# A change to a kernel

A Trainium2 kernel in Tile. Each change is traced through the code before it is run; then its result is given, and at the end why.

## The inputs

From the reference program:

~~~python
kernel_name = 'mk_decoder_preln_d2_seqx_r8_2ca469'
~~~

The reference program's inputs, by name, type and shape:

~~~text
x: float32 [8, 256, 256]
ctx_2048: float32 [8, 64, 256]
mask_BxSx4224_bf0: bool [8, 256, 528]
L0_attn_wq: float32 [256, 256]
L0_attn_bq: float32 [256]
L0_attn_wk: float32 [256, 256]
L0_attn_bk: float32 [256]
L0_attn_wv: float32 [256, 256]
L0_attn_bv: float32 [256]
L0_attn_wo: float32 [256, 256]
L0_attn_bo: float32 [256]
L0_xattn_wq: float32 [256, 256]
L0_xattn_wk: float32 [256, 256]
L0_xattn_wv: float32 [256, 256]
L0_xattn_wo: float32 [256, 256]
L0_ffn_router_weight: float32 [8, 256]
L0_ffn_w_in: float32 [8, 1024, 256]
L0_ffn_w_out: float32 [8, 256, 512]
L0_ffn_bias: float32 [256]
L1_attn_Wq: float32 [16, 256, 16]
L1_attn_bq: float32 [16, 16]
L1_attn_Wk: float32 [4, 256, 16]
L1_attn_bk: float32 [4, 16]
L1_attn_Wv: float32 [4, 256, 16]
L1_attn_bv: float32 [4, 16]
L1_xattn_Wq: float32 [256, 256]
L1_xattn_bq: float32 [256]
L1_xattn_Wkv: float32 [256, 512]
L1_xattn_bkv: float32 [512]
L1_xattn_Wp: float32 [256, 256]
L1_xattn_bp: float32 [256]
L1_ffn_w_router: float32 [256, 16]
L1_ffn_we1: float32 [16, 256, 128]
L1_ffn_we3: float32 [16, 256, 128]
L1_ffn_we2: float32 [16, 128, 256]
L1_ffn_ws1: float32 [256, 512]
L1_ffn_ws3: float32 [256, 512]
L1_ffn_ws2: float32 [512, 256]
~~~

## The kernel

This version passes the check below. Parts that the changes do not touch are left out, as marked.

~~~python
from contextlib import ExitStack
import numpy as np
import concourse.bass as bass
import concourse.tile as tile
from concourse import mybir
from concourse._compat import with_exitstack
from concourse.masks import make_causal_mask, make_identity
F32 = mybir.dt.float32
F32R = mybir.dt.float32r
BF16 = mybir.dt.bfloat16
F16 = mybir.dt.float16
U32 = mybir.dt.uint32
I32 = mybir.dt.int32
U16 = mybir.dt.uint16
U8 = mybir.dt.uint8
AF = mybir.ActivationFunctionType
ALU = mybir.AluOpType
AX = mybir.AxisListType
PSUM = bass.MemoryType.PSUM
DRAM = bass.MemoryType.DRAM
P = 128
B, S, D = 8, 256, 256
M = 64
H, HD = 16, 16
GQ = 4
G = 4
GT = B * S // G
NT = GT // P
BG = B // G
KD = D // P
E0, K0, H0 = 8, 2, 512
E1, K1, H1, HS1 = 16, 4, 128, 512
EPS = 1e-5
MASKED = -1e30
ROUND = 1.5 * 2.0**23
TWO_1024 = float(np.array([1024, 1024], np.float16).view(np.float32)[0])
LN255 = float(np.log(255.0))
LN_UP = float(np.log(16384.0))
PAIRS = ((0, 0), (0, 1), (1, 0))
VP = 3 * HD + 1
@with_exitstack
def decoder(ctx: ExitStack, tc: tile.TileContext, t: dict, out: bass.AP):
    nc = tc.nc
    const = ctx.enter_context(tc.tile_pool(name="const", bufs=1))
    raws = ctx.enter_context(tc.tile_pool(name="weights", bufs=2))
    xp = ctx.enter_context(tc.tile_pool(name="resid", bufs=1))
    shared = ctx.enter_context(tc.tile_pool(name="shared", bufs=2))
    small = ctx.enter_context(tc.tile_pool(name="small", bufs=4))
    dram_rows = ctx.enter_context(tc.tile_pool(name="rows", bufs=1, space=DRAM))
    dram = ctx.enter_context(tc.tile_pool(name="scratch", bufs=2, space=DRAM))
    split_pool = ctx.enter_context(ExitStack())
    ws = [None]
    def open_split(name, bufs):
        ws[0] = split_pool.enter_context(tc.tile_pool(name=f"split_{name}", bufs=bufs))
# ... lines 55 to 57 left out
    def open_psum(phase, name, same=(), **banks):
        of_tag.clear()
        for tag, bufs in banks.items():
            psum[tag] = phase.enter_context(
                tc.tile_pool(name=f"ps_{tag}_{name}", bufs=bufs, space=PSUM)
            )
        of_tag.update({tag: "mm" for tag in same})
    def in_psum(tag, shape, name, dtype=F32):
        tag = of_tag.get(tag, tag)
        return psum[tag].tile(shape, dtype, tag=tag, name=name)
    def bank(tag):
        return psum["sc"].tile([P, 512], F32, tag="sc", name=f"sc_{tag}")
    def turned(shape, name, dtype=F32):
        return in_psum("tp", shape, name, dtype)
    def product(shape, name):
        return in_psum("mm", shape, name)
    flip = [0]
    def evacuate(dst, src):
        flip[0] ^= 1
        if flip[0]:
            nc.vector.tensor_copy(dst, src)
        else:
            nc.scalar.copy(dst, src)
# ... lines 81 to 83 left out
    for g in range(G):
        xg = xp.tile([P, NT, D], F32, tag=f"x{g}", name=f"x{g}")
        nc.sync.dma_start(xg, x_tok[g])
        xs.append(xg)
    def load_rows(dst, src):
        n = src.shape[-1]
        view = dst.rearrange("p (k n) -> p k n", n=n)
        nc.sync.dma_start(view, src.rearrange("(k p) n -> p k n", p=P))
        return view
    def load_row(name, src):
        row = const.tile([P, src.shape[-1]], F32, tag=name, name=name)
        nc.sync.dma_start(row, src.partition_broadcast(P))
        return row
    def load_cols(name, src):
        cols = const.tile(list(src.shape), F32, tag=name, name=name)
        nc.sync.dma_start(cols, src)
        return cols
    def high(dst, src, scale=1.0, bias=None):
        if bias is not None:
            nc.scalar.activation(dst, src, AF.Identity, bias=bias, scale=float(scale))
        elif scale != 1.0:
            nc.scalar.mul(dst, src, float(scale))
        else:
            nc.scalar.copy(dst, src)
    def low(dst, src, h, scale=1.0, bias=None):
        h = h.bitcast(F32)
        if bias is not None:
            assert scale == 1.0
            nc.vector.scalar_tensor_tensor(dst, src, bias, h, ALU.add, ALU.subtract)
        elif scale != 1.0:
            nc.vector.scalar_tensor_tensor(dst, src, float(scale), h, ALU.mult, ALU.subtract)
        else:
            nc.vector.tensor_tensor(dst, src, h, ALU.subtract)
    def load_split(name, src, scale=1.0):
        n = src.shape[-1]
        raw = raws.tile([P, KD, n], F32, tag="raw", name=f"raw_{name}", bufs=2)
        nc.sync.dma_start(raw, src.rearrange("(k p) n -> p k n", p=P))
        h = ws[0].tile([P, KD, n], F32R, tag="ws", name=f"{name}_h")
        l = ws[0].tile([P, KD, n], F32R, tag="ws", name=f"{name}_l")
        high(h, raw, scale)
        low(l, raw, h, scale)
        return h, l
# ... lines 126 to 133 left out
    ident = const.tile([P, P], F32, tag="ident", name="ident")
    make_identity(nc, ident)
    causal = raws.tile([P, P], F32, tag="raw", name="causal", bufs=2)
    make_causal_mask(nc, causal, MASKED)
    ident4 = const.tile([P, 4, P], BF16, tag="ident4", name="ident4")
    nc.gpsimd.tensor_copy(ident4, ident.unsqueeze(1).to_broadcast([P, 4, P]))
    ident_bf = ident4[:, 0]
    causal4 = const.tile([P, 4, P], BF16, tag="causal4", name="causal4")
    nc.gpsimd.tensor_copy(causal4, causal.unsqueeze(1).to_broadcast([P, 4, P]))
    causal_bf = causal4[:, 0]
    ones = const.tile([P, P], BF16, tag="ones", name="ones")
    nc.vector.memset(ones, 1.0)
    earlier = const.tile([P, P], BF16, tag="earlier", name="earlier")
    nc.vector.tensor_scalar(earlier, causal, MASKED / 2, None, ALU.is_le)
    blank = const.tile([P, 2, D + 4], F32, tag="blank", name="blank")
    nc.vector.memset(blank.bitcast(I32), 1 << 20)
    nc.gpsimd.memset(blank[:, :, :D], 0.0)
    minus_half = const.tile([P, NT], F32, tag="minus_half", name="minus_half")
    nc.gpsimd.memset(minus_half, -0.5)
    pos_i = const.tile([P, S], I32, tag="pos_i", name="pos_i")
    nc.gpsimd.iota(pos_i, pattern=[[1, S]], base=0, channel_multiplier=0)
    pos = const.tile([P, S], F32, tag="pos", name="pos")
    nc.vector.tensor_copy(pos, pos_i)
    region = const.tile([P, E1], F32, tag="region", name="region")
    nc.vector.tensor_scalar(region, pos[:, :E1], float(B * S), None, ALU.mult)
    def load_context(pool, name):
        kv = pool.tile([M, B, D], F32, tag="ctx_kv", name=f"ctx_kv_{name}", bufs=1)
        nc.sync.dma_start(kv, t["ctx"].rearrange("b m d -> m b d"))
        ct = pool.tile([P, KD, B * M], F32, tag="ctx_t", name=f"ctx_t_{name}", bufs=1)
        for k in range(KD):
            tp = turned([P, B, M], f"ctx_t_{name}{k}")
            for b in range(B):
                nc.tensor.transpose(tp[:, b, :], kv[:, b, k * P : (k + 1) * P], ident[:M, :M])
            evacuate(ct[:, k, :], tp.rearrange("p b m -> p (b m)"))
        return kv, ct
    def norm_pairs(first, n_tiles, name, rows=None):
        name = f"{name}_{first}"
        g, at = divmod(first, NT)
        xg = xs[g][:, at : at + n_tiles, :]
        stats = small.tile([P, NT, 6], F32, tag="stats", name=f"stats_{name}")
        mv = small.tile([P, NT, 2], F32, tag="mv", name=f"mv_{name}")
        for n in range(n_tiles):
            nc.vector.bn_stats(stats[:, n, :], xg[:, n, :])
            nc.vector.bn_aggr(mv[:, n, :], stats[:, n, :])
        rstd = small.tile([P, NT], F32, tag="rstd", name=f"rstd_{name}")
        some = slice(0, n_tiles)
        nc.gpsimd.tensor_scalar(rstd[:, some], mv[:, some, 1], EPS, None, ALU.add)
        nc.gpsimd.tensor_tensor(rstd[:, some], rstd[:, some], minus_half[:, some], ALU.pow)
        for n in range(0, n_tiles, 2):
            if rows is None:
                xn = shared.tile([P, 2, D], F32, tag="xn", name=f"xn_{name}{n}")
            else:
                xn = rows[:, n : n + 2, :D]
            tp = turned([P, KD, 2, P], f"tpx_{name}{n}")
            for i in range(2):
                nc.vector.tensor_scalar(
                    xn[:, i, :], xg[:, n + i, :], mv[:, n + i, 0:1], rstd[:, n + i : n + i + 1],
                    ALU.subtract, ALU.mult,
                )
                for k in range(KD):
                    nc.tensor.transpose(tp[:, k, i, :], xn[:, i, k * P : (k + 1) * P], ident)
            yield n, tp.rearrange("p k i q -> p k (i q)")
    def normalised2(first, n_tiles, name, pool, bufs=2, rows=None, tag="x"):
        shape = [P, KD, n_tiles * P]
        xh = pool.tile(shape, F32R, tag=f"{tag}h", name=f"xh_{name}{first}", bufs=bufs)
        xl = pool.tile(shape, F32R, tag=f"{tag}l", name=f"xl_{name}{first}", bufs=bufs)
        for n, tp in norm_pairs(first, n_tiles, name, rows):
            cols = slice(n * P, (n + 2) * P)
            high(xh[:, :, cols], tp)
            low(xl[:, :, cols], tp, xh[:, :, cols])
        return xh, xl
    def project2(ps, lhs, rhs, lcols, rcols, ks=range(KD)):
        ks = list(ks)
        for k in ks:
            for i, (a, b) in enumerate(PAIRS):
                nc.tensor.matmul(
                    ps, lhs[a][:, k, lcols], rhs[b][:, k, rcols],
                    start=(k == ks[0] and i == 0), stop=(k == ks[-1] and i == 2),
                )
    def add_row(g, row):
        for n in range(NT):
            nc.gpsimd.tensor_tensor(xs[g][:, n, :], xs[g][:, n, :], row, ALU.add)
    def per_head(ap):
        return ap.unsqueeze(2).to_broadcast([P, H, HD])
    def tile_cols(n):
        return slice(n * P, (n + 1) * P)
    def advance(stream):
        if stream is not None:
            next(stream, None)
    def finish_stream(stream):
        if stream is not None:
            for _ in stream:
                pass
    STACKED = ((0, 0, 0, 1, 1, 2), (0, 1, 2, 0, 1, 0))
    ALIBI_ROW = 6 * HD
    SOON = 200
    RING = 3
    def stacked(st, parts, heads, b, which):
        rows = parts.rearrange("c (d h) s -> (c d) h s", h=heads)
# ... lines 233 to 243 left out
    def split_heads(work, name, g, x2, w2, bias, chunks, rows, q):
        scr = dram.tile([3, chunks * rows, GT], BF16, tag=f"scr_{q}", name=f"scr{q}_{name}{g}")
        for c in range(chunks):
            ps = product([P, GT], f"qk{q}_{name}{g}{c}")
            project2(ps[:rows], w2, x2, slice(c * rows, (c + 1) * rows), slice(None))
            three = work.tile([P, 3, GT], BF16, tag="three", name=f"three{q}_{name}{g}{c}", bufs=2)
            f = work.tile([P, GT], F32, tag="qkf", name=f"qkf{q}_{name}{g}{c}", bufs=2)
# ... lines 251 to 262 left out
    def split_values(work, name, g, x2, w2, row, heads):
        v = work.tile([P, NT, heads, VP], BF16, tag="v3", name=f"v3_{name}{g}", bufs=3)
# ... lines 265 to 267 left out
        for n in range(0, NT, per):
# ... lines 269 to 271 left out
            f = work.tile([P, per, heads, HD], F32, tag="vf", name=f"vf_{name}{g}{n}", bufs=2)
# ... lines 273 to 283 left out
    def attention(name, work, ring, top_row, ahead, kv_head, finish, each_slot=None):
        HU = 4
        NU = H // HU
        qk, values, nms, es, ets, os = {}, {}, {}, {}, {}, {}
        def prepare(g):
            x = yield from ahead(g, qk)
            values[g] = x
        def load(s):
            g, b = divmod(s, BG)
            while g not in qk:
                wanted[0] = max(wanted[0], g)
                next(every)
            scr_q, scr_k, k_heads = qk[g]
            stacked(ring[s % RING][0], scr_q, H, b, 0)
            stacked(ring[s % RING][1], scr_k, k_heads, b, 1)
        def maxima(s, c):
            tag = f"{name}{s}{c}"
            qst, kst = ring[s % RING]
            if c == 0:
                nms[s] = work.tile([P, 2, H], F32, tag="nm", name=f"nm_{tag}", bufs=3)
            nm = nms[s]
            def head(ps, h, qi, first):
                nc.tensor.matmul(
                    ps, qst[:top_row, h, qi * P : (qi + 1) * P],
                    kst[:top_row, kv_head(h), : (qi + 1) * P], start=first, stop=False,
                )
# ... lines 310 to 323 left out
        def shift(s):
            tag = f"{name}{s}"
            nm = nms.pop(s)
            parts = work.tile([P, 2, 2, H], BF16, tag="nmp", name=f"nmp_{tag}", bufs=2)
# ... lines 328 to 336 left out
            rows = work.tile([2 * H, 2, P], BF16, tag="nmr", name=f"nmr_{tag}", bufs=2)
# ... lines 338 to 341 left out
        def weights(s, c):
            tag = f"{name}{s}{c}"
            qst, kst = ring[s % RING]
            e = work.tile([P, 3, 512], F32, tag="e", name=f"e_{tag}", bufs=2)
            def head(ps, h, ki, first):
                nc.tensor.matmul(
                    ps, kst[: top_row + 2, kv_head(h), ki * P : (ki + 1) * P],
                    qst[: top_row + 2, h, ki * P :], start=first, stop=False,
                )
# ... lines 351 to 363 left out
            et = work.tile([P, 2, 3, 512], F16, tag="et", name=f"et_{tag}", bufs=3)
# ... lines 365 to 368 left out
        def outputs(s, c):
# ... lines 370 to 386 left out
            if c == 0:
                os[s] = work.tile([P, 2, H, HD], F32, tag="o", name=f"o_{tag}", bufs=2)
            a = work.tile([P, 2, HU, VP], F32, tag="avs", name=f"avs_{tag}", bufs=2)
            nc.scalar.copy(a, av)
            rz = small.tile([P, 2, HU], F32, tag="rz8", name=f"rz_{tag}")
# ... lines 392 to 399 left out
        def all_prepared():
            for g in range(G):
                while wanted[0] < g:
                    yield
                yield from prepare(g)
# ... lines 405 to 408 left out
        LAG = NU + 2
        AHEAD = 3
        def of(i):
            return units[i] if 0 <= i < len(units) else None
# ... lines 413 to 432 left out
    def turned_parts(name, o):
        flat = o.rearrange("p h d -> p (h d)")
        tp = turned([P, KD, P], f"tpo_{name}")
        for k in range(KD):
            nc.tensor.transpose(tp[:, k, :], flat[:, tile_cols(k)], ident)
        ot = [
            shared.tile([P, KD, P], F32R, tag=f"ot{i}", name=f"ot{i}_{name}") for i in range(2)
        ]
        high(ot[0], tp)
        low(ot[1], tp, ot[0])
        return ot
    T = B * S
    TS = 2 * P
    RW = D + 4
    class Moe:
        def __init__(self, name, experts, k):
            self.name, self.experts, self.k = name, experts, k
            self.steps = (T * k + experts * (TS - 1)) // TS
            spare = (self.steps - T * k // TS) * TS
            self.rows = -(-(experts * T + spare) // 512) * 512
            self.x = dram_rows.tile([self.rows, RW], F32, tag=f"x_{name}", name=f"x_{name}")
            self.y = dram_rows.tile([T * k, D], F32, tag=f"y_{name}", name=f"y_{name}")
            self.blank = []
            self.stream = self.fill()
            self.scattered = []
            self.gathered = []
        def fill(self):
            flat = self.x.rearrange("(n p r i) w -> n p r (i w)", p=P, r=2, i=2)
            src = blank.rearrange("p i w -> p (i w)").unsqueeze(1).to_broadcast([P, 2, 2 * RW])
            for n in range(self.rows // 512):
                yield nc.sync.dma_start(flat[n], src)
    def fill(m, pieces, since):
        for _ in range(pieces):
            if r := next(m.stream, None):
                after(r, [since])
    def after(instruction, others):
        for o in others:
            tc.add_manual_dep(
                instruction.ins, o.ins.name,
                mybir.DependencyInfo(mybir.DependencyClass.Sync, mybir.DependencyReason.DATA),
                reason="rows in DRAM",
            )
    def scatter(group, members, dst, rows, src, limit):
        r = nc.gpsimd.indirect_dma_start(
            out=dst, out_offset=bass.IndirectOffsetOnAxis(ap=rows, axis=0),
            in_=src, in_offset=None, bounds_check=limit - 1, oob_is_err=False,
        )
        tc.declare_no_dep(r.ins, group=group, reason="each row has one writer")
        tc.add_to_no_dep_group(group, r.ins)
        members.append(r)
        return r
    moe0, moe1 = Moe("f0", E0, K0), Moe("f1", E1, K1)
    NS = S // P
    class Router:
        def __init__(self, m, pool, weights, bufs, each=None):
            self.m, self.pool, self.weights = m, pool, weights
            self.bufs, self.each = bufs, each
            self.top = const.tile([P, T // P, 8], F32, tag="top", name=f"top_{m.name}")
            self.cum = None
            k = m.k
            self.dest = pool.tile(
                [P, T // P, k], I32, tag=f"dest_{m.name}", name=f"dest_{m.name}", bufs=1
            )
            nc.gpsimd.iota(
                self.dest, pattern=[[P * k, T // P], [-1, k]], base=k - 1, channel_multiplier=k
            )
        def sequence(self, s):
            m, pool = self.m, self.pool
            e, k, tag = m.experts, m.k, f"{m.name}_{s}"
            rows = pool.tile([P, NS, RW], F32, tag="rows", name=f"rows_{tag}", bufs=self.bufs)
            x2 = normalised2(s * NS, NS, f"r{m.name}", pool, 1, rows, "rx")
# ... lines 504 to 506 left out
            yield
            lg = in_psum("rt", [P, NS, e], f"r_{tag}")
            for n in range(NS):
                project2(lg[:, n, :], x2, self.weights, tile_cols(n), slice(None))
            logits = small.tile([P, NS, e], F32, tag=f"logits{e}", name=f"logits_{tag}")
            nc.vector.tensor_copy(logits, lg)
            yield
            index = small.tile([P, NS, 8], U32, tag="index", name=f"index_{tag}")
# ... lines 515 to 518 left out
            at = small.tile([P, NS, k], F32, tag=f"at{k}", name=f"at_{tag}")
            nc.vector.tensor_copy(at, index[:, :, :k])
            hot = pool.tile([P, NS, k, e], F32, tag="hot", name=f"hot_{tag}")
# ... lines 522 to 527 left out
            sent = pool.tile([P, NS, e], BF16, tag="sent", name=f"sent_{tag}")
            with nc.allow_low_precision("small whole numbers"):
                nc.vector.tensor_reduce(sent, hot.rearrange("p n k e -> p n e k"), AX.X, ALU.add)
            cum = pool.tile([P, NS + 1, e], BF16, tag="cum", name=f"cum_{tag}")
# ... lines 532 to 547 left out
            place = pool.tile([P, NS, e], F32, tag="place", name=f"place_{tag}")
# ... lines 549 to 554 left out
            slot = pool.tile([P, NS, k], F32, tag="slot", name=f"slot_{tag}")
            nc.vector.tensor_reduce(slot, hot, AX.X, ALU.add)
            slot_i = pool.tile([P, NS, k], I32, tag="slot_i", name=f"slot_i_{tag}")
# ... lines 558 to 565 left out
            if self.each:
                self.each(s, x2)
        def gates(self, scale):
            k, name = self.m.k, self.m.name
            shape = [P, T // P, k]
            w = const.tile(shape, F32, tag=f"w_{name}", name=f"w_{name}")
            nc.vector.tensor_tensor(
                w, self.top[:, :, :k], self.top[:, :, 0:1].to_broadcast(shape), ALU.subtract
            )
            nc.scalar.activation(w, w, AF.Exp)
            z = const.tile([P, T // P, 1], F32, tag=f"z_{name}", name=f"z_{name}")
            nc.vector.tensor_reduce(z.rearrange("p n o -> p (n o)"), w, AX.X, ALU.add)
            nc.vector.reciprocal(z, z)
            if scale != 1.0:
                nc.vector.tensor_scalar(z, z, scale, None, ALU.mult)
            nc.vector.tensor_tensor(w, w, z.to_broadcast(shape), ALU.mult)
            return w
    def steps_of(router, pool):
# ... lines 584 to 587 left out
        full = pool.tile([1, e], F32, tag="full", name=f"full_{m.name}", bufs=1)
        nc.vector.tensor_scalar(full, total[:1], TS / 2 - 0.5, 1.0 / TS, ALU.add, ALU.mult)
        nc.vector.tensor_scalar(full, full, ROUND, ROUND, ALU.add, ALU.subtract)
        until = [pool.tile([1, e], F32, tag=f"until{i}", name=f"until{i}_{m.name}", bufs=1) for i in range(2)]
# ... lines 592 to 600 left out
        past = pool.tile([1, n, e], F32, tag="past", name=f"past_{m.name}", bufs=1)
        shape = [1, n, e]
# ... lines 603 to 606 left out
        which = pool.tile([1, n], F32, tag="which", name=f"which_{m.name}", bufs=1)
        nc.vector.tensor_reduce(which, past, AX.X, ALU.add)
        nc.vector.tensor_tensor(past, past, full.unsqueeze(1).to_broadcast(shape), ALU.mult)
        first = pool.tile([1, n], F32, tag="first", name=f"first_{m.name}", bufs=1)
# ... lines 611 to 614 left out
        table = const.tile([1, 2, n], I32, tag=f"table_{m.name}", name=f"table_{m.name}")
# ... lines 616 to 619 left out
    def experts(m, pool, table, weights, chunks, deep, each_step=None):
        cols = weights.shape[-1]
        n_in = chunks * P
        for s in range(m.steps):
# ... lines 624 to 632 left out
            xr = pool.tile([P, 2, RW], F32, tag="xr", name=f"xr_{tag}", bufs=3)
# ... lines 634 to 639 left out
            to = pool.tile([P, 2], I32, tag="to", name=f"to_{tag}", bufs=6)
            nc.vector.tensor_reduce(to, xr[:, :, D:].bitcast(I32), AX.X, ALU.min)
            raw = pool.tile([P, cols], F32, tag="wraw", name=f"wraw_{tag}", bufs=deep)
            nc.sync.dma_start(raw, weights[bass.ds(which, 1)].rearrange("o p n -> (o p) n"))
            w2 = [pool.tile([P, cols], F32R, tag=f"w{i}", name=f"w{i}_{tag}", bufs=deep) for i in range(2)]
# ... lines 645 to 654 left out
            x2 = [pool.tile([P, KD, TS], F32R, tag=f"xt{i}", name=f"xt{i}_{tag}", bufs=deep) for i in range(2)]
# ... lines 656 to 658 left out
            h2 = [pool.tile([P, chunks, TS], F32R, tag=f"ht{i}", name=f"ht{i}_{tag}", bufs=deep) for i in range(2)]
            per = min(2, chunks)
            for c in range(0, chunks, per):
                pair = [psum[a].tile([P, per, TS], F32, tag=a, name=f"{a}_{tag}{c}") for a in ("ha", "hb")]
# ... lines 663 to 672 left out
            ys = pool.tile([P, 2, D], F32, tag="ys", name=f"ys_{tag}", bufs=2)
# ... lines 674 to 681 left out
    def gated2(dst, pair, pool, name):
        shape = list(pair[0].shape)
        sil = pool.tile(shape, F32, tag="sil", name=f"sil_{name}")
        nc.scalar.activation(sil, pair[0], AF.Silu)
        nc.vector.tensor_tensor(sil, sil, pair[1], ALU.mult)
        high(dst[0], sil)
        low(dst[1], sil, dst[0])
    def combine(m, pool, gates, bufs, last=None):
        for s in range(B):
            y = pool.tile([P, NS, m.k, D], F32, tag="rows", name=f"yc_{m.name}{s}", bufs=bufs)
# ... lines 692 to 696 left out
            for i in range(NS):
                g, n = divmod(s * NS + i, NT)
                for j in range(m.k):
                    nc.vector.scalar_tensor_tensor(
                        xs[g][:, n, :], y[:, i, j, :], gates[:, s * NS + i, j : j + 1], xs[g][:, n, :],
                        ALU.mult, ALU.add,
                    )
                if last:
                    last(g, n)
    def load_router(name, src, e):
        raw = const.tile([P, KD, e], F32, tag=f"{name}_raw", name=f"{name}_raw")
        nc.sync.dma_start(raw, src.rearrange("(k p) e -> p k e", p=P))
        r = [const.tile([P, KD, e], F32R, tag=f"{name}{i}", name=f"{name}{i}") for i in range(2)]
        high(r[0], raw)
        low(r[1], raw, r[0])
        return r
    r0 = load_router("r0", t["l0_router"], E0)
    r1 = load_router("r1", t["l1_router"], E1)
    shared_rows = dram_rows.tile([2, B, P, KD * S], F32, tag="shared_x", name="shared_x")
    def shared_x(s, x2):
        for i in range(2):
            nc.sync.dma_start(
                shared_rows[i, s], x2[i].rearrange("p k t -> p (k t)").bitcast(F32)
            )
    l0_bq4 = const.tile([P, KD], F32, tag="l0_bq4", name="l0_bq4")
    nc.vector.tensor_scalar(l0_bq4, l0_bq, 0.25, None, ALU.mult)
    def attention_ring(pool, k_heads, top_row):
        ring = []
        for i in range(RING):
            st = []
            for name, heads in (("qst", H), ("kst", k_heads)):
                st.append(pool.tile([P, heads, S], BF16, tag=f"{name}{i}", name=f"{name}{i}", bufs=1))
            nc.gpsimd.dma_start(st[1][top_row : top_row + 2], t["ones"][:, :k_heads])
            ring.append(st)
        return ring
    with ExitStack() as phase:
        pool = phase.enter_context(tc.tile_pool(name="a0", bufs=2))
# ... lines 734 to 738 left out
        def ahead0(g, qk):
            x2 = normalised2(g * NT, NT, "a0", pool, 1)
            add_row(g, l0_bo)
            yield
            scr_q = yield from split_heads(pool, "a0", g, x2, l0_wq, l0_bq4, KD, P, 1)
            scr_k = yield from split_heads(pool, "a0", g, x2, l0_wk, l0_bk, KD, P, 0)
            qk[g] = scr_q, scr_k, H
            return (yield from split_values(pool, "a0", g, x2, l0_wv, l0_bv, H))
        def finish0(s, qi, o):
            g, n = divmod(2 * s + qi, NT)
            ps = product([P, D], f"wo0_{s}{qi}")
            project2(ps, turned_parts(f"a0{s}{qi}", o), l0_wo, slice(None), slice(None))
            nc.vector.tensor_tensor(xs[g][:, n, :], ps, xs[g][:, n, :], ALU.add)
# ... lines 752 to 757 left out
    ctx_parts = [dram_rows.tile([D, B * M], F32, tag=f"ctx{i}", name=f"ctx_part{i}") for i in range(2)]
    with ExitStack() as phase:
        keep = phase.enter_context(tc.tile_pool(name="x0_keep", bufs=1))
        open_psum(phase, "x0", sc=3, tp=2, mm=2, rt=1)
        SK = S + M
        ctx_th, ctx_tl = (
            keep.tile([P, KD, B * M], F32R, tag=f"ctx_t{i}", name=f"ctx_t{i}") for i in "hl"
        )
        ctx_kvs = [keep.tile([M, B, D], F32R, tag=f"ctx_kv{i}", name=f"ctx_kv{i}") for i in range(2)]
        with tc.tile_pool(name="x0_first", bufs=1) as pool:
# ... lines 768 to 774 left out
        pool = phase.enter_context(tc.tile_pool(name="x0", bufs=2))
        router0 = Router(moe0, pool, r0, 2)
        def two_parts(shape, tag, name):
            return [pool.tile(shape, F32R, tag=f"{tag}{i}", name=f"{name}_{i}") for i in range(2)]
        def split2(dst, src, at):
            high(at(dst[0]), src)
            low(at(dst[1]), src, at(dst[0]))
# ... lines 782 to 809 left out
        def first(s):
# ... lines 811 to 813 left out
            nm = small.tile([P, 2], F32, tag="nm", name=f"nm_{tag}")
            e = pool.tile([P, 2, SK], F32, tag="ex", name=f"e_{tag}")
            z = small.tile([P, 2], F32, tag="z", name=f"z_{tag}")
# ... lines 817 to 830 left out
            rz = small.tile([P, 2], F32, tag="rz2", name=f"rz_{tag}")
# ... lines 832 to 872 left out
        def all_prepared():
            for g in range(G):
                ready[g] = yield from ahead_x0(g)
        STEPS = 9
        every = all_prepared()
        for _ in range(STEPS + 1):
# ... lines 879 to 898 left out
    with ExitStack() as phase:
        pool = phase.enter_context(tc.tile_pool(name="f0", bufs=2))
        open_psum(phase, "f0", tp=2, mm=2, ha=2, hb=2)
        bias0 = load_row("bias0", t["l0_ffn_bias"])
        def each_step(s, at):
            fill(moe1, 2, at)
            if s < T // P:
                g, n = divmod(s, NT)
                after(nc.gpsimd.tensor_tensor(xs[g][:, n], xs[g][:, n], bias0, ALU.add), [at])
# ... lines 908 to 918 left out
    NM = B * M // P
    HALF = H // 2
    TH = 4
    x1_stack = ctx.enter_context(ExitStack())
    keep = x1_stack.enter_context(tc.tile_pool(name="x1_keep", bufs=1))
    asks = x1_stack.enter_context(tc.tile_pool(name="x1_queries", bufs=2))
    y_wq = load_split("y_wq", t["l1x_wq"], 0.25)
    y_wk = load_split("y_wk", t["l1x_wkv"][:, :D])
    y_wv = load_split("y_wv", t["l1x_wkv"][:, D:])
    y_bk = load_row("y_bk", t["l1x_bkv"][:D])
    y_bv = load_cols("y_bv", t["l1x_bv"])
    y_bq = load_row("y_bq", t["l1x_bq"])
    y_bp = load_row("y_bp", t["l1x_bp"])
    nc.vector.tensor_scalar(y_bq, y_bq, 0.25, None, ALU.mult)
    vy = keep.tile([P, NM, H, 2, HD], BF16, tag="vy", name="vy")
    off = keep.tile([P, P], F32R, tag="off", name="off")
    vsum = keep.tile([P, H * 2 * HD], F32R, tag="vsum", name="vsum")
    y_wp = [ws[0].tile([P, KD, D], F32R, tag="ws", name=f"y_wp{i}") for i in range(2)]
    scr_k = dram_rows.tile([2 * D, B * M], F32, tag="scr_k", name="scr_k")
    scr_q = {}
    def scale_and_inverse(amax, shape, name):
        s = small.tile(shape, F32, tag="qs", name=f"qs_{name}")
        nc.vector.tensor_scalar(s, amax, 1.0 / 127.0, 1e-8, ALU.mult, ALU.max)
        rs = small.tile(shape, F32, tag="qrs", name=f"qrs_{name}")
        nc.vector.reciprocal(rs, s)
        return s, rs
    def quantised_rows(scr, cols, name, ps_of, bias, sign=1.0):
        y = asks.tile([P, D], F32, tag="y", name=f"y_{name}")
        nc.vector.tensor_tensor(y, ps_of(), bias, ALU.add)
        yh = y.rearrange("p (h d) -> p h d", d=HD)
        amax = small.tile([P, H], F32, tag="amax", name=f"amax_{name}")
        nc.vector.tensor_reduce(amax, yh, AX.X, ALU.max, apply_absolute_value=True)
        s, rs = scale_and_inverse(amax, [P, H], name)
        yield
        nc.gpsimd.tensor_tensor(yh, yh, per_head(rs), ALU.mult)
        nc.vector.tensor_scalar(y, y, ROUND, ROUND, ALU.add, ALU.subtract)
        nc.gpsimd.tensor_tensor(yh, yh, per_head(s), ALU.mult)
        yield
        tp = turned([P, KD, P], f"tpy_{name}")
        for k in range(KD):
            nc.tensor.transpose(tp[:, k, :], y[:, tile_cols(k)], ident)
        two = asks.tile([P, 2, KD, P], F32R, tag="xtwo", name=f"two_{name}")
        high(two[:, 0], tp, sign)
        low(two[:, 1], tp, two[:, 0], sign)
        nc.sync.dma_start(
            scr[:, cols].rearrange("(m p) t -> p m t", p=P),
            two.rearrange("p c k t -> p (c k) t").bitcast(F32),
        )
        yield
    def load_stack(dst, scr, parts):
        for c, part in enumerate(parts):
            nc.sync.dma_start(
                dst[c * HD : (c + 1) * HD].bitcast(F32),
                scr[part * D : (part + 1) * D].rearrange("(h d) t -> d h t", d=HD),
            )
    def contexts(pool):
        ctx2 = [pool.tile([P, KD, B * M], F32R, tag=f"ctx{i}", name=f"x1ctx{i}") for i in range(2)]
        for i in range(2):
            nc.sync.dma_start(ctx2[i].bitcast(F32), ctx_parts[i].rearrange("(k p) t -> p k t", p=P))
        for n in range(NM):
            def keys(n=n):
                ps = product([P, D], f"ky{n}")
                project2(ps, ctx2, y_wk, tile_cols(n), slice(None))
                return ps
            yield from quantised_rows(scr_k, tile_cols(n), f"k{n}", keys, y_bk, -1.0)
        wp_raw = raws.tile([P, KD, D], F32, tag="raw", name="raw_wp", bufs=2)
        nc.sync.dma_start(wp_raw, t["l1x_wp"].rearrange("(k p) n -> p k n", p=P))
        for c in range(KD):
            ps = product([P, B * M], f"vy{c}")
            project2(ps, y_wv, ctx2, tile_cols(c), slice(None))
            yv = pool.tile([P, B * M], F32, tag="yv", name=f"yv{c}")
            nc.scalar.activation(yv, ps, AF.Identity, bias=y_bv[:, c : c + 1])
            amax = small.tile([P, 1], F32, tag="amaxv", name=f"amaxv{c}")
# ... lines 992 to 997 left out
            upper = pool.tile([P, B * M], F32, tag="upper", name=f"upper{c}")
            nc.vector.tensor_scalar(upper, yv, 1.0 / 16, ROUND, ALU.mult, ALU.add)
            parts = pool.tile([P, 2, B * M], BF16, tag="vparts", name=f"vparts{c}")
# ... lines 1001 to 1015 left out
        ps = product([P, H * 2 * HD], "vsum")
# ... lines 1017 to 1025 left out
    def queries():
        for s in range(B):
            while attended[0] <= s:
                yield
            x2 = normalised2(s * NS, NS, "x1", asks, 1)
            for i in range(NS):
                g, n = divmod(s * NS + i, NT)
                nc.gpsimd.tensor_tensor(xs[g][:, n], xs[g][:, n], y_bp, ALU.add)
            yield
            for i in range(NS):
                tn = s * NS + i
                def ps_of(i=i, tn=tn):
                    ps = product([P, D], f"q_{tn}")
                    project2(ps, x2, y_wq, tile_cols(i), slice(None))
                    return ps
                scr_q[tn] = dram.tile([2 * D, P], F32, tag="scr_xq", name=f"scr_xq{tn}", bufs=16)
                yield from quantised_rows(scr_q[tn], slice(None), f"q{tn}", ps_of, y_bq)
                asked[0] = tn + 1
    asking = queries()
    with ExitStack() as phase:
        pool = phase.enter_context(tc.tile_pool(name="a1", bufs=2))
        open_psum(phase, "a1", sc=4, tp=2, mm=2)
        ring = attention_ring(pool, GQ, ALIBI_ROW)
        def ahead1(g, qk):
            x2 = normalised2(g * NT, NT, "a1", pool, 1)
            yield
            scr_q = yield from split_heads(pool, "a1", g, x2, l1_wq, l1_bq, KD, P, 1)
            scr_k = yield from split_heads(pool, "a1", g, x2, l1_wk, l1_bk, 1, GQ * HD, 0)
            qk[g] = scr_q, scr_k, GQ
            return (yield from split_values(pool, "a1", g, x2, l1_wv, l1_bv, GQ))
        first = phase.enter_context(tc.tile_pool(name="x1_first", bufs=1))
        preparing = contexts(first)
        def each_slot(at):
            advance(preparing)
            if asked[0] < 2 * NS:
                advance(asking)
        def finish1(s, qi, o):
            g, n = divmod(2 * s + qi, NT)
            nc.gpsimd.tensor_tensor(
                xs[g][:, n, :], xs[g][:, n, :], o.rearrange("p h d -> p (h d)"), ALU.add
            )
            if qi:
                attended[0] = s + 1
# ... lines 1069 to 1072 left out
    with ExitStack() as phase:
        pool = phase.enter_context(tc.tile_pool(name="x1", bufs=2))
        open_psum(phase, "x1", same=("tp", "rt"), sc=5, mm=2, av=1)
        kst = pool.tile([P, H, B * M], F32R, tag="xkst", name="xkst", bufs=1)
# ... lines 1077 to 1081 left out
        for i in range(2):
            tl = pool.tile([P, H, P], F32R, tag=f"xqst{i}", name=f"xqst{i}", bufs=1)
# ... lines 1084 to 1087 left out
        for i in range(4):
            tl = pool.tile([P, TH, B * M], F16, tag=f"e16{i}", name=f"e16{i}", bufs=1)
# ... lines 1090 to 1093 left out
        def load_queries(tn):
            while asked[0] <= tn:
                next(asking)
            load_stack(qsts[tn % 2], scr_q.pop(tn), (0, 0, 1))
        n_heads = G * NT * H
        LAG = 14
        e_of, t_of, z_of, av_of, later = {}, {}, {}, {}, []
        def weights_of(hi):
# ... lines 1102 to 1106 left out
            sc = psum["sc"].tile([P, B * M], F32, tag="sc", name=f"sc_x1{hi}")
# ... lines 1108 to 1110 left out
            if j == 0:
                e_of[chunk] = steps16[chunk % 4]
                if h == 0:
                    z_of[tn] = small.tile([P, H], F32, tag="zx", name=f"z_x1{tn}")
            nm = small.tile([P, 1], F32, tag="nmx", name=f"nm_x1{hi}", bufs=8)
            unused = pool.tile([P, B * M], BF16, tag="unused", name=f"unused_x1{hi}", bufs=3)
# ... lines 1117 to 1121 left out
            if j == TH - 1:
                t_of[chunk] = pool.tile([P, TH * NM, P], F16, tag="eT", name=f"eT{chunk}", bufs=4)
# ... lines 1124 to 1126 left out
        def product_of(hi):
            tn, h = divmod(hi, H)
            chunk, j = divmod(hi, TH)
            if h == 0:
                av_of[tn] = psum["av"].tile([P, H, 2, HD], F32, tag="av", name=f"av_x1{tn}")
# ... lines 1132 to 1142 left out
        def finish1(tn):
            rz = small.tile([P, H], F32, tag="rz", name=f"rz_x1{tn}")
            nc.vector.reciprocal(rz, z_of.pop(tn))
            a = pool.tile([P, H, 2, HD], F32, tag="avx", name=f"a_x1{tn}")
            nc.scalar.copy(a, av_of.pop(tn))
            o = pool.tile([P, H, HD], F32, tag="o", name=f"o_x1{tn}")
            nc.gpsimd.tensor_tensor(o, a[:, :, 0], a[:, :, 1], ALU.add)
            nc.gpsimd.tensor_tensor(o, o, per_head(rz), ALU.mult)
            done[tn] = o
        def finish2(tn):
            done[tn] = turned_parts(f"x1{tn}", done[tn])
        def finish3(tn):
            g, n = divmod(tn, NT)
            ps = product([P, D], f"wp_x1{tn}")
            project2(ps, done.pop(tn), y_wp, slice(None), slice(None))
            nc.vector.tensor_tensor(xs[g][:, n, :], ps, xs[g][:, n, :], ALU.add)
            s, last = divmod(tn, NS)
            if last:
                routes.append(router1.sequence(s))
# ... lines 1162 to 1180 left out
    with ExitStack() as phase:
        pool = phase.enter_context(tc.tile_pool(name="f1", bufs=2))
        open_psum(phase, "f1", tp=2, mm=1, ha=2, hb=2, rt=1)
        shared_w = []
        for name, src in (("ws1", t["l1_ws1"]), ("ws3", t["l1_ws3"]), ("ws2", t["l1_ws2"])):
            n = src.shape[-1]
            k = src.shape[0] // P
            raw = pool.tile([P, k, n], F32, tag="wsraw", name=f"raw_{name}", bufs=1)
            nc.sync.dma_start(raw, src.rearrange("(k p) n -> p k n", p=P))
            two = [
                pool.tile([P, k, n], F32R, tag=f"{name}{i}", name=f"{name}{i}", bufs=1)
                for i in range(2)
            ]
            high(two[0], raw)
            low(two[1], raw, two[0])
            shared_w.append(two)
        ws1, ws3, ws2 = shared_w
        def shared_expert(s):
            x2 = [pool.tile([P, KD, S], F32R, tag=f"sx{i}", name=f"sx{i}_{s}") for i in range(2)]
            for i in range(2):
                nc.sync.dma_start(
                    x2[i].rearrange("p k t -> p (k t)").bitcast(F32), shared_rows[i, s]
                )
            h2 = [
                pool.tile([P, HS1 // P, S], F32R, tag=f"sh{i}", name=f"sh{i}_{s}", bufs=2)
                for i in range(2)
            ]
            per = 2
            for c in range(0, HS1 // P, per):
                pair = [
                    psum[a].tile([P, per, S], F32, tag=a, name=f"{a}_s1{s}{c}") for a in ("ha", "hb")
                ]
                for a, w in enumerate((ws1, ws3)):
                    for i in range(per):
                        project2(pair[a][:, i], w, x2, tile_cols(c + i), slice(None))
                gated2([a[:, c : c + per] for a in h2], pair, pool, f"s1{s}{c}")
            for i in range(NS):
                g, n = divmod(s * NS + i, NT)
                y = product([P, D], f"ys_s1{g}{n}")
                project2(y, h2, ws2, tile_cols(i), slice(None), range(HS1 // P))
                nc.vector.scalar_tensor_tensor(
                    xs[g][:, n, :], y, 1.0 / (K1 + 1.0), xs[g][:, n, :], ALU.mult, ALU.add
                )
# ... lines 1224 to 1226 left out
        def each_step(s, at):
            if s % 8 == 7 and s // 8 < 5:
                shared_expert(2 + s // 8)
# ... lines 1230 to 1235 left out
def _by_dim(w):
    return w.reshape(w.shape[0], -1, HD).transpose(0, 2, 1).reshape(w.shape[0], -1)
def _cols(v):
    return v.reshape(-1, P).T
def _packed(*weights):
    return np.concatenate(
        [
            w.reshape(w.shape[0], -1, P, w.shape[2]).transpose(0, 2, 1, 3).reshape(w.shape[0], P, -1)
            for w in weights
        ],
        2,
    )
def _alibi():
    start = 2.0 ** (-8.0 / H)
    left = np.array([start * start**h for h in range(H)], np.float32)
    ones, place = np.ones((H, S), np.float32), np.tile(np.arange(S, dtype=np.float32), (H, 1))
    slope = []
    for _ in range(3):
        whole, exponent = np.frexp(left)
        slope.append(np.ldexp(np.round(whole * 2.0**8), exponent - 8).astype(np.float32))
        left = left - slope[-1]
    slope = [s[:, None] * ones for s in slope]
    return np.stack([np.stack([*slope, *[place] * 3]), np.stack([*[place] * 3, *[-s for s in slope]])])
def _laid_out(i):
    def heads(w):
        return w.transpose(1, 0, 2).reshape(D, -1)
# ... lines 1262 to 1304 left out
def kernel(**inputs):
# ... lines 1306 to 1309 left out
    for name, a in _laid_out({k: np.asarray(v) for k, v in inputs.items()}).items():
        arrays[f"in_{name}"] = np.ascontiguousarray(a)
        args[name] = nc.dram_tensor(
            f"in_{name}", a.shape, mybir.dt.from_np(a.dtype), kind="ExternalInput"
        ).ap()
    out = nc.dram_tensor("out", (B, S, D), F32, kind="ExternalOutput").ap()
# ... lines 1316 to 1320 left out
~~~

## The check

Each version is built for the chip and then run in the instruction-level simulator with its race detector on. The run must end, and the outputs must be finite and agree with the reference within bounds. A version can fail by a data race, a semaphore race, a deadlock, NaN or inf, wrong values, a read of memory that it has not written, or a refusal by the build. The simulator fills memory that was never written with NaN and refuses most reads of bytes that still belong to an earlier tile. Tile gives a tile its slot at its first write; tiles of one tag take their slots in the order in which the code first writes them, while other ready work may be reordered; a deadlock over slots is found when the kernel is built. The race detector takes semaphore waits and drains, with what follows from them, as order. Queue order serves between TensorE's matmuls and transposes, except in the row-tile case below; on another engine it does not order a compute instruction's write after an earlier compute instruction's read, whatever the distance. It also counts as data races, when nothing orders them, two engines on one PSUM bank and 32-partition quadrant, reads included; two matmuls from different row tiles of one tiling mode into one bank and quadrant; and two Pool instructions in which different Q7 cores both read or both write the same 16 partitions, the cores being counted from each operand's start partition. A wait on an engine's compute instruction covers its earlier compute instructions. Most reads of SBUF or PSUM bytes last written under another tensor's name are refused, padding included.

## Change 1, to the kernel above

~~~diff
--- before.py
+++ after.py
@@ -143,6 +143,8 @@
     causal_bf = causal4[:, 0]
     ones = const.tile([P, P], BF16, tag="ones", name="ones")
     nc.vector.memset(ones, 1.0)
+    one_row = const.tile([1, P], F32R, tag="one_row", name="one_row")
+    nc.vector.memset(one_row.bitcast(F32), 1.0)
     earlier = const.tile([P, P], BF16, tag="earlier", name="earlier")
     nc.vector.tensor_scalar(earlier, causal, MASKED / 2, None, ALU.is_le)
     blank = const.tile([P, 2, D + 4], F32, tag="blank", name="blank")
@@ -166,7 +168,7 @@
                 nc.tensor.transpose(tp[:, b, :], kv[:, b, k * P : (k + 1) * P], ident[:M, :M])
             evacuate(ct[:, k, :], tp.rearrange("p b m -> p (b m)"))
         return kv, ct
-    def norm_pairs(first, n_tiles, name, rows=None):
+    def norm_pairs(first, n_tiles, name, rows=None, on_pool=False):
         name = f"{name}_{first}"
         g, at = divmod(first, NT)
         xg = xs[g][:, at : at + n_tiles, :]
@@ -179,6 +181,10 @@
         some = slice(0, n_tiles)
         nc.gpsimd.tensor_scalar(rstd[:, some], mv[:, some, 1], EPS, None, ALU.add)
         nc.gpsimd.tensor_tensor(rstd[:, some], rstd[:, some], minus_half[:, some], ALU.pow)
+        if on_pool:
+            shift = small.tile([P, NT], F32, tag="nshift", name=f"nshift_{name}")
+            nc.gpsimd.tensor_tensor(shift[:, some], mv[:, some, 0], rstd[:, some], ALU.mult)
+            nc.gpsimd.tensor_scalar(shift[:, some], shift[:, some], -1.0, None, ALU.mult)
         for n in range(0, n_tiles, 2):
             if rows is None:
                 xn = shared.tile([P, 2, D], F32, tag="xn", name=f"xn_{name}{n}")
@@ -186,29 +192,39 @@
                 xn = rows[:, n : n + 2, :D]
             tp = turned([P, KD, 2, P], f"tpx_{name}{n}")
             for i in range(2):
-                nc.vector.tensor_scalar(
-                    xn[:, i, :], xg[:, n + i, :], mv[:, n + i, 0:1], rstd[:, n + i : n + i + 1],
-                    ALU.subtract, ALU.mult,
-                )
+                col = slice(n + i, n + i + 1)
+                if on_pool:
+                    nc.gpsimd.tensor_scalar(
+                        xn[:, i, :], xg[:, n + i, :], rstd[:, col], shift[:, col],
+                        ALU.mult, ALU.add,
+                    )
+                else:
+                    nc.vector.tensor_scalar(
+                        xn[:, i, :], xg[:, n + i, :], mv[:, col, 0], rstd[:, col],
+                        ALU.subtract, ALU.mult,
+                    )
                 for k in range(KD):
                     nc.tensor.transpose(tp[:, k, i, :], xn[:, i, k * P : (k + 1) * P], ident)
             yield n, tp.rearrange("p k i q -> p k (i q)")
-    def normalised2(first, n_tiles, name, pool, bufs=2, rows=None, tag="x"):
+    def normalised2(first, n_tiles, name, pool, bufs=2, on_pool=False):
         shape = [P, KD, n_tiles * P]
-        xh = pool.tile(shape, F32R, tag=f"{tag}h", name=f"xh_{name}{first}", bufs=bufs)
-        xl = pool.tile(shape, F32R, tag=f"{tag}l", name=f"xl_{name}{first}", bufs=bufs)
-        for n, tp in norm_pairs(first, n_tiles, name, rows):
+        xh = pool.tile(shape, F32R, tag="xh", name=f"xh_{name}{first}", bufs=bufs)
+        xl = pool.tile(shape, F32R, tag="xl", name=f"xl_{name}{first}", bufs=bufs)
+        for n, tp in norm_pairs(first, n_tiles, name, None, on_pool):
             cols = slice(n * P, (n + 2) * P)
             high(xh[:, :, cols], tp)
             low(xl[:, :, cols], tp, xh[:, :, cols])
         return xh, xl
-    def project2(ps, lhs, rhs, lcols, rcols, ks=range(KD)):
+    def project2(ps, lhs, rhs, lcols, rcols, ks=range(KD), row=None):
         ks = list(ks)
+        for i in range(2 if row else 0):
+            nc.tensor.matmul(ps, one_row, row[i], start=(i == 0), stop=False)
         for k in ks:
             for i, (a, b) in enumerate(PAIRS):
                 nc.tensor.matmul(
                     ps, lhs[a][:, k, lcols], rhs[b][:, k, rcols],
-                    start=(k == ks[0] and i == 0), stop=(k == ks[-1] and i == 2),
+                    start=(not row and k == ks[0] and i == 0),
+                    stop=(k == ks[-1] and i == 2),
                 )
     def add_row(g, row):
         for n in range(NT):
@@ -500,14 +516,20 @@
             m, pool = self.m, self.pool
             e, k, tag = m.experts, m.k, f"{m.name}_{s}"
             rows = pool.tile([P, NS, RW], F32, tag="rows", name=f"rows_{tag}", bufs=self.bufs)
-            x2 = normalised2(s * NS, NS, f"r{m.name}", pool, 1, rows, "rx")
+            xt = pool.tile([P, KD, S], F32, tag="rxt", name=f"rxt_{tag}", bufs=1)
+            for _, tp in norm_pairs(s * NS, NS, f"r{m.name}", rows, True):
+                nc.scalar.copy(xt, tp)
             nc.gpsimd.tensor_copy(
                 rows[:, :, D : D + k].bitcast(I32), self.dest[:, s * NS : (s + 1) * NS]
             )
             yield
             lg = in_psum("rt", [P, NS, e], f"r_{tag}")
             for n in range(NS):
-                project2(lg[:, n, :], x2, self.weights, tile_cols(n), slice(None))
+                for k in range(KD):
+                    nc.tensor.matmul(
+                        lg[:, n, :], xt[:, k, tile_cols(n)], self.weights[:, k, :],
+                        start=(k == 0), stop=(k == KD - 1),
+                    )
             logits = small.tile([P, NS, e], F32, tag=f"logits{e}", name=f"logits_{tag}")
             nc.vector.tensor_copy(logits, lg)
             yield
@@ -564,7 +586,7 @@
                     )
                     yield
             if self.each:
-                self.each(s, x2)
+                self.each(s, xt)
         def gates(self, scale):
             k, name = self.m.k, self.m.name
             shape = [P, T // P, k]
@@ -704,20 +726,14 @@
                 if last:
                     last(g, n)
     def load_router(name, src, e):
-        raw = const.tile([P, KD, e], F32, tag=f"{name}_raw", name=f"{name}_raw")
-        nc.sync.dma_start(raw, src.rearrange("(k p) e -> p k e", p=P))
-        r = [const.tile([P, KD, e], F32R, tag=f"{name}{i}", name=f"{name}{i}") for i in range(2)]
-        high(r[0], raw)
-        low(r[1], raw, r[0])
+        r = const.tile([P, KD, e], F32, tag=name, name=name)
+        nc.sync.dma_start(r, src.rearrange("(k p) e -> p k e", p=P))
         return r
     r0 = load_router("r0", t["l0_router"], E0)
     r1 = load_router("r1", t["l1_router"], E1)
-    shared_rows = dram_rows.tile([2, B, P, KD * S], F32, tag="shared_x", name="shared_x")
-    def shared_x(s, x2):
-        for i in range(2):
-            nc.sync.dma_start(
-                shared_rows[i, s], x2[i].rearrange("p k t -> p (k t)").bitcast(F32)
-            )
+    shared_rows = dram_rows.tile([B, P, KD * S], F32, tag="shared_x", name="shared_x")
+    def shared_x(s, xt):
+        nc.sync.dma_start(shared_rows[s], xt.rearrange("p k t -> p (k t)"))
     l0_bq4 = const.tile([P, KD], F32, tag="l0_bq4", name="l0_bq4")
     nc.vector.tensor_scalar(l0_bq4, l0_bq, 0.25, None, ALU.mult)
     def attention_ring(pool, k_heads, top_row):
@@ -925,11 +941,17 @@
     y_wq = load_split("y_wq", t["l1x_wq"], 0.25)
     y_wk = load_split("y_wk", t["l1x_wkv"][:, :D])
     y_wv = load_split("y_wv", t["l1x_wkv"][:, D:])
-    y_bk = load_row("y_bk", t["l1x_bkv"][:D])
+    def load_row2(name, src, scale=1.0):
+        raw = keep.tile([1, D], F32, tag=f"{name}_raw", name=f"{name}_raw")
+        nc.sync.dma_start(raw, src.unsqueeze(0))
+        two = [keep.tile([1, D], F32R, tag=f"{name}{i}", name=f"{name}{i}") for i in range(2)]
+        high(two[0], raw, scale)
+        low(two[1], raw, two[0], scale)
+        return two
+    y_bk = load_row2("y_bk", t["l1x_bkv"][:D])
     y_bv = load_cols("y_bv", t["l1x_bv"])
-    y_bq = load_row("y_bq", t["l1x_bq"])
+    y_bq = load_row2("y_bq", t["l1x_bq"], 0.25)
     y_bp = load_row("y_bp", t["l1x_bp"])
-    nc.vector.tensor_scalar(y_bq, y_bq, 0.25, None, ALU.mult)
     vy = keep.tile([P, NM, H, 2, HD], BF16, tag="vy", name="vy")
     off = keep.tile([P, P], F32R, tag="off", name="off")
     vsum = keep.tile([P, H * 2 * HD], F32R, tag="vsum", name="vsum")
@@ -942,9 +964,9 @@
         rs = small.tile(shape, F32, tag="qrs", name=f"qrs_{name}")
         nc.vector.reciprocal(rs, s)
         return s, rs
-    def quantised_rows(scr, cols, name, ps_of, bias, sign=1.0):
+    def quantised_rows(scr, cols, name, ps_of, sign=1.0):
         y = asks.tile([P, D], F32, tag="y", name=f"y_{name}")
-        nc.vector.tensor_tensor(y, ps_of(), bias, ALU.add)
+        nc.scalar.copy(y, ps_of())
         yh = y.rearrange("p (h d) -> p h d", d=HD)
         amax = small.tile([P, H], F32, tag="amax", name=f"amax_{name}")
         nc.vector.tensor_reduce(amax, yh, AX.X, ALU.max, apply_absolute_value=True)
@@ -978,9 +1000,9 @@
         for n in range(NM):
             def keys(n=n):
                 ps = product([P, D], f"ky{n}")
-                project2(ps, ctx2, y_wk, tile_cols(n), slice(None))
+                project2(ps, ctx2, y_wk, tile_cols(n), slice(None), row=y_bk)
                 return ps
-            yield from quantised_rows(scr_k, tile_cols(n), f"k{n}", keys, y_bk, -1.0)
+            yield from quantised_rows(scr_k, tile_cols(n), f"k{n}", keys, -1.0)
         wp_raw = raws.tile([P, KD, D], F32, tag="raw", name="raw_wp", bufs=2)
         nc.sync.dma_start(wp_raw, t["l1x_wp"].rearrange("(k p) n -> p k n", p=P))
         for c in range(KD):
@@ -1027,7 +1049,7 @@
         for s in range(B):
             while attended[0] <= s:
                 yield
-            x2 = normalised2(s * NS, NS, "x1", asks, 1)
+            x2 = normalised2(s * NS, NS, "x1", asks, 1, True)
             for i in range(NS):
                 g, n = divmod(s * NS + i, NT)
                 nc.gpsimd.tensor_tensor(xs[g][:, n], xs[g][:, n], y_bp, ALU.add)
@@ -1036,10 +1058,10 @@
                 tn = s * NS + i
                 def ps_of(i=i, tn=tn):
                     ps = product([P, D], f"q_{tn}")
-                    project2(ps, x2, y_wq, tile_cols(i), slice(None))
+                    project2(ps, x2, y_wq, tile_cols(i), slice(None), row=y_bq)
                     return ps
                 scr_q[tn] = dram.tile([2 * D, P], F32, tag="scr_xq", name=f"scr_xq{tn}", bufs=16)
-                yield from quantised_rows(scr_q[tn], slice(None), f"q{tn}", ps_of, y_bq)
+                yield from quantised_rows(scr_q[tn], slice(None), f"q{tn}", ps_of)
                 asked[0] = tn + 1
     asking = queries()
     with ExitStack() as phase:
@@ -1197,10 +1219,10 @@
         ws1, ws3, ws2 = shared_w
         def shared_expert(s):
             x2 = [pool.tile([P, KD, S], F32R, tag=f"sx{i}", name=f"sx{i}_{s}") for i in range(2)]
-            for i in range(2):
-                nc.sync.dma_start(
-                    x2[i].rearrange("p k t -> p (k t)").bitcast(F32), shared_rows[i, s]
-                )
+            xt = pool.tile([P, KD, S], F32, tag="sxt", name=f"sxt_{s}")
+            nc.sync.dma_start(xt.rearrange("p k t -> p (k t)"), shared_rows[s])
+            high(x2[0], xt)
+            low(x2[1], xt, x2[0])
             h2 = [
                 pool.tile([P, HS1 // P, S], F32R, tag=f"sh{i}", name=f"sh{i}_{s}", bufs=2)
                 for i in range(2)
~~~

### Trace

1. Hunks in order.
 a. `one_row`, [1, 128] F32R in `const`, is memset through an F32 bitcast.
 b. `norm_pairs` gains `on_pool`: tag `nshift` [P, NT] in `small`, two Pool ops, and the normalisation itself on Pool as `x*rstd + shift`.
 c. `normalised2` loses `rows` and `tag`, and gains `on_pool`.
 d. `project2` gains `row`: two K = 1 matmuls open the group.
 e. `Router.sequence`: one F32 tile `rxt` replaces `rxh`/`rxl`; the logits come from plain F32 matmuls in a new loop `for k in range(KD)`; `each` receives `xt`.
 f. `load_router` returns one F32 tile; `shared_rows` becomes [B, P, KD*S].
 g. `load_row2` makes [1, D] pairs in `keep`; `quantised_rows` loses `bias` and copies PSUM on ScalarE.
 h. Keys and queries pass `row=`; queries normalise on Pool.
 i. `shared_expert` loads `sxt` and splits it there.

2. `one_row`: who writes it before the K = 1 matmuls? `nc.vector.memset(one_row.bitcast(F32), 1.0)` covers all 128 elements of partition 0, in the same tile and under its name. 1.0 is exact in any rounded format. `row[i]` is [1, 256], written by `high` and `low` after the DMA into `raw`. For 0.25, `high` gives r(0.25b) and `low` gives 0.25b minus that. Contraction is 1 on both sides and the output is [128, 256], which is 1 KiB in one bank. Closed.

3. `project2` flags with a row: i = 0 has start=True and i = 1 False. Then `start=(not row and ...)` is False for all six products, and stop is set on the last. The first matmul clears the bits and writes all 128 partitions by 256 columns; the rest add. The K = 1 and K = 128 matmuls are not two different row tiles of one tiling mode. Both begin at partition 0 and sit on one queue, where the Trainium skill (TensorE page) has matmuls complete in program order. With row=None, `range(2 if row else 0)` is empty and the old flags return. Closed.

4. `norm_pairs` on Pool: `shift = mean*rstd*(-1)`, then `x*rstd + shift`, equal to (x-mean)*rstd. `mv[:, some, 0]` is [P, n] and `rstd[:, col]` is [P, 1]. All operands are SBUF, which Pool may use, and each starts at partition 0, so each Q7 core stays on its own 16 partitions. `nshift` is read through `n_tiles` columns, and exactly those are written. Closed.

5. Router `xt`: NS = 2, so `range(0, 2, 2)` gives one trip, and `tp` viewed as [P, 2, 256] matches [P, KD, S]. The copy fills the whole tile. The bufs=1 lifetime ends at `each`, the same point as the former `rxh`. F32 weights meet an F32 stationary, so the dtypes agree.

6. Names in `sequence`: `e, k, tag = m.experts, m.k, ...` sets k = 2 for moe0 and 4 for moe1. The tail copy `rows[:, :, D : D + k]` uses it correctly. Then comes
 `for n in range(NS): for k in range(KD): nc.tensor.matmul(...)`.
 Is k restored afterwards? First trip n = 0: k = 0, 1. Last trip n = 1: k = 0, 1. After the loop k = KD - 1 = 1. It is a statement loop in the generator's own scope, so it rebinds the local. No printed line sets k again, and `yield` preserves locals.

7. What follows with k = 1: `at` is [P, 2, 1] with tag `at1`; `index[:, :, :k]` keeps only the top choice; `hot` is [P, 2, 1, e]; `slot` and `slot_i` are [P, 2, 1]. These shapes agree with each other, so the printed lines show no shape refusal. `sent` sums one choice per token. Lines 522 to 565 are partly left out (the scatter loop included), but `slot_i` has one destination per token, so only 2048 rows can be dispatched for moe0 instead of 4096.

8. Does `Moe` shrink too? It does not: `self.steps = (T * k + experts * (TS - 1)) // TS` used m.k = 2: (4096 + 2040)//256 = 23. `self.y` has T*k = 4096 rows. `dest` came from the iota with m.k, giving numbers 2t + 1 and 2t. `combine` allocates `[P, NS, m.k, D]` and loops `for j in range(m.k)` with `gates[..., j : j + 1]`, and `gates` takes `self.m.k`. So all 4096 rows of `y` are wanted.

9. Who writes `y`? `to` is one number per row of x, from `tensor_reduce(... ALU.min)`; the blank value 1 << 20 marks an unused row. 2048 dispatched rows name at most 2048 distinct rows of `y`, so at least 2048 of its 4096 rows have no writer. The only printed fill is for `self.x`, none for `self.y`. The load inside `combine` is left out, but its destination and the reads of `y[:, i, j, :]` for j = 0, 1 are printed. Those bytes are DRAM never written, which the simulator fills with NaN.

10. Is anything met earlier, inside `experts`? `spare = (23 - 16) * 256 = 1792`; rows = 16384 + 1792 = 18176, rounded up to 18432. The spare area relies on at least 16 full steps. With 2048 tokens over 8 experts the full steps number from 8 to at most 15, so 8 to 15 steps are left over. If leftover steps march through the area after expert 7, as the `spare` formula suggests, the area holds 2048/256 = 8 of them. Nine or more would run past row 18432. The lines that form `first` and load `xr` are left out, so this stays possible only; it would be an access out of bounds.

11. Remaining places. `load_router`: [P, KD, e] F32 loaded by DMA, and column `[:, k, :]` is [P, e], in order. `shared_rows[s]` is written from `xt` as [P, 512] and read back by `sxt` in the same shape; both ends are F32. `high(x2[0], xt)` then `low` fill both parts. `quantised_rows` callers pass (scr, cols, name, ps_of) with -1.0 only for keys, matching the new signature. `nc.scalar.copy(y, ps_of())` reads [P, D] of PSUM, legal for ScalarE.

12. Weighing. The bias row, the Pool normalisation and the shared-row change all close. The rebound `k` does not: it is certain on every schedule, builds with consistent shapes, and starves the expert stage of half the rows that `combine` reads. A leftover step beyond the row buffer may be met first, and the unwritten rows of `y` are met in any case. Both are reads outside what was written or allocated. NaN as the reported symptom is the nearest alternative. The forecast is a failing run by a read of unwritten or out-of-range memory.

Verdict before the run: it reads memory that it has not written, or goes out of bounds (chance of passing: 3 in 100).

### Result

The version read memory that it had not written, or went out of bounds.

~~~text
OOBError: RegAP byte_offset=19169280 out of bounds for memref x_f0_148 with byte size max_offset=19169280
~~~

## Trying a fix

Steps 6 and 10 found it: the loop `for k in range(KD)` in `sequence` leaves k = 1. The message's 19169280 is 18432 rows of `x_f0` times 260 * 4 bytes, so the offset is exactly the buffer's end. The loop needs its own name.

~~~diff
--- before.py
+++ after.py
@@ -526,8 +526,8 @@
             lg = in_psum("rt", [P, NS, e], f"r_{tag}")
             for n in range(NS):
-                for k in range(KD):
+                for kd in range(KD):
                     nc.tensor.matmul(
-                        lg[:, n, :], xt[:, k, tile_cols(n)], self.weights[:, k, :],
-                        start=(k == 0), stop=(k == KD - 1),
+                        lg[:, n, :], xt[:, kd, tile_cols(n)], self.weights[:, kd, :],
+                        start=(kd == 0), stop=(kd == KD - 1),
                     )
             logits = small.tile([P, NS, e], F32, tag=f"logits{e}", name=f"logits_{tag}")
~~~

With `kd` as the loop name, k stays 2 and 4, so 4096 and 8192 rows are dispatched and the step count fits `x_f0` and its sibling again. No tile or space changes. Later phases were hidden by the stop: the K = 1 bias matmuls, whose rounding can flip a quantised value, and the `sxt` path. Both look sound, so a pass is likely. Chance of passing: 87 in 100.

The patched version passed the check.

The run confirms that `kd` cures the fault and that all later phases pass in the simulator; the patched version was not run on a chip. Nothing of the change is given up, and no order is added. One clause of the forecast is false: "No tile or space changes", since `at`, `hot`, `slot` and `slot_i` regain their full k.

## Why change 1 failed

The rule that decides is Python scoping: a `for` statement in a generator body rebinds that generator's local, and `yield` keeps the rebound value. Before the change the loop over `KD` ran inside `project2`, whose k is its own, so the k of `sequence` was safe. That the access reported is the `xr` load of a leftover step is likely, since the lines that form its start are left out. A chip would be harmed: by the code half the rows of `self.y` have no writer, yet `combine` reads all of them (not run).

The trace in hindsight. The forecast was right. Step 6 decided it, by running the loop to its last trip and finding k = 1 afterwards; step 10 then reached the row that the message reports. Steps 6, 8 and 10 hold when recounted. The result settles step 10's doubt, left "possible only": the run did reach the end of the row buffer. Steps 7, 9 and 10 rested partly on left-out lines (the scatter, the load in `combine`, the forming of `first`), and said so. Step 9's unwritten rows of `y` follow from the same rebinding, were not reached by the failing run, and are gone in the patched version. Step 12's clause that these rows "are met in any case" is false, since the access out of bounds ended the run first. With 4096 dispatched rows at least 16 of the 23 steps are full, so at most 7 are left over, which is what `spare` = 7 * 256 provides.

To carry over. When a change inlines a helper's loop into a longer function, check whether its loop variable is already a local that later lines read, and carry its final value into the sizes computed elsewhere from the original.
